# A change to a kernel

A Trainium2 kernel in Tile for eight cores. Each change is traced through the code before it is run; then its result is given, and at the end why.

## The inputs

From the reference program:

~~~python
kernel_name = 'mk_xattn_ffn_d1_seqx_r8_02c0a2'
~~~

The reference program's inputs, by name, type and shape, before any split over the cores:

~~~text
x: bfloat16 [4, 256, 128]
ctx_512: bfloat16 [4, 64, 64]
L0_xattn_Wk: bfloat16 [128, 128]
L0_xattn_bk: bfloat16 [128]
L0_xattn_Wq: bfloat16 [128, 128]
L0_xattn_bq: bfloat16 [128]
L0_xattn_Wv: bfloat16 [128, 128]
L0_xattn_bv: bfloat16 [128]
L0_xattn_Wck: bfloat16 [64, 128]
L0_xattn_bck: bfloat16 [128]
L0_xattn_Wcq: bfloat16 [128, 128]
L0_xattn_bcq: bfloat16 [128]
L0_xattn_Wcv: bfloat16 [64, 128]
L0_xattn_bcv: bfloat16 [128]
L0_xattn_Wp: bfloat16 [128, 128]
L0_xattn_bp: bfloat16 [128]
L0_ffn_Wr: bfloat16 [128, 32]
L0_ffn_br: bfloat16 [32]
L0_ffn_Wg_s: bfloat16 [128, 64]
L0_ffn_bg_s: bfloat16 [64]
L0_ffn_Wu_s: bfloat16 [128, 64]
L0_ffn_bu_s: bfloat16 [64]
L0_ffn_Wd_s: bfloat16 [64, 128]
L0_ffn_bd_s: bfloat16 [128]
L0_ffn_Wg: bfloat16 [32, 128, 64]
L0_ffn_bg: bfloat16 [32, 64]
L0_ffn_Wu: bfloat16 [32, 128, 64]
L0_ffn_bu: bfloat16 [32, 64]
L0_ffn_Wd: bfloat16 [32, 64, 128]
L0_ffn_bd: bfloat16 [32, 128]
~~~

## The kernel

This version passes the check below.

~~~python
import ml_dtypes
import numpy as np
from concourse import bass, mybir
from concourse.libnrt import PhysicalAddress, get_dma_mask_from_physical
from concourse.replica_groups import logical_to_physical_core_id
ACT = mybir.ActivationFunctionType
ALU = mybir.AluOpType
AX = mybir.AxisListType
BF = mybir.dt.bfloat16
F32 = mybir.dt.float32
NE = 8
EPS = 1e-5
P_ = "L0_xattn_"
F_ = "L0_ffn_"
def input_shard_spec():
    batch = ("core_a", "core_b")
    return {"x": (batch, None, None), "ctx_512": (batch, None, None)}
def parity_table():
    t = np.zeros((8, 128, 320), np.float32)
    for r in range(8):
        a = r % 2
        t[r, :, 0:128] = np.eye(128) * (1 - a)
        t[r, :, 128:256] = np.eye(128) * a
        pp, q = np.arange(64)[:, None], np.arange(64)[None, :]
        t[r, 0:64, 256:320] = pp <= q
        t[r, 64:128, 256:320] = pp <= q - (1 - a)
    return t.astype(ml_dtypes.bfloat16)
def static_table():
    t = np.zeros((128, 132), np.float32)
    t[:, 0:128] = np.eye(128)
    for hh in range(4):
        t[:, 128 + hh] = (np.arange(128) % 32) // 8 == hh
    return t.astype(ml_dtypes.bfloat16)
def chunk_table():
    t = np.zeros((128, 2, 4, 128), np.float32)
    for c in range(4):
        for z in range(2):
            for kk in range(4):
                t[32 * (2 * (c % 2) + z) + 16 * z + 4 * c + kk, c // 2, kk, :] = 1
    return t.reshape(128, 1024).astype(ml_dtypes.bfloat16)
def kernel(tc, ins, outs):
    nc = tc.nc
    PE, V, A, G, SP = nc.tensor, nc.vector, nc.scalar, nc.gpsimd, nc.sync
    out = outs[0]
    ptab = nc.inline_tensor(parity_table(), name="ptab")
    stab = nc.inline_tensor(static_table(), name="stab")
    ctab = nc.inline_tensor(chunk_table(), name="ctab")
    X, F = (lambda n: ins[P_ + n]), (lambda n: ins[F_ + n])
    with (
        tc.sbuf_pool(name="w", bufs=1) as wp,
        tc.psum_pool(name="ps", bufs=1) as ps,
        tc.manual_schedule(),
    ):
        def sb(shape, name, dt=BF):
            return wp.tile(shape, dt, name=name)
        def pt(bank, shape, name, dt=F32):
            return ps.tile(shape, dt, name=name, offset=2048 * bank)
        def load(eng, src, shape, name):
            t = sb(shape, name)
            eng.dma_start(out=t[:], in_=src)
            return t
        def mm(o, l, r, start=True, stop=True, **kw):
            return PE.matmul(o, lhsT=l, rhs=r, start=start, stop=stop, **kw)
        def acc(o, l, r, start=False):
            mm(o, l, r, start, True, skip_group_check=True)
        ones = sb([128, 128], "ones")
        V.memset(ones[:], 1.0)
        ctx = sb([128, 128], "ctx")
        V.memset(ctx[:], 0.0)
        rows = sb([128, 1312], "rows")
        V.memset(rows[:, 0:512], 0.0)
        V.memset(rows[:, 512:1312], 0.0)
        wc2 = sb([128, 2, 128], "wc2")
        V.memset(wc2[64:128], 0.0)
        wgu = sb([128, 2, 128], "wgu")
        V.memset(wgu[:, :, 64:128], 0.0)
        wds = sb([128, 128], "wds")
        V.memset(wds[64:128], 0.0)
        x_sb = load(SP, ins["x"][0].rearrange("(p a) c -> p a c", a=2), [128, 2, 128], "x_sb")
        A.preload_act_table_set("abs_reciprocal_sqrt_and_small")
        pid = A.partition_id()
        ct = load(A, ptab[bass.ds(pid, 1), :, :].rearrange("o p f -> p (o f)"), [128, 320], "ct")
        wcq = load(A, X("Wcq")[:, :], [128, 128], "wcq")
        SP.dma_start(out=ctx[0:64, 0:64], in_=ins["ctx_512"][0])
        st = load(SP, stab[:, :], [128, 132], "st")
        wq = load(SP, X("Wq")[:, :], [128, 128], "wq")
        wk = load(SP, X("Wk")[:, :], [128, 128], "wk")
        SP.dma_start(out=wc2[0:64, 0, :], in_=X("Wck")[:, :])
        wv = load(SP, X("Wv")[:, :], [128, 128], "wv")
        SP.dma_start(out=wc2[0:64, 1, :], in_=X("Wcv")[:, :])
        wpj = load(SP, X("Wp")[:, :], [128, 128], "wpj")
        R = {}
        off = 0
        for n, k in [(P_ + "bq", 128), (P_ + "bk", 128), (P_ + "bcq", 128), (P_ + "bck", 128),
                     (P_ + "bv", 128), (P_ + "bcv", 128), (P_ + "bp", 128),
                     (F_ + "bg_s", 128), (F_ + "bu_s", 128), (F_ + "bd_s", 128), (F_ + "br", 32)]:
            R[n] = rows[:, off : off + k]
            off += k
        def load_row(n):
            k = ins[n].shape[0]
            G.dma_start(out=R[n][0:1, 0:k], in_=ins[n].rearrange("(o n) -> o n", o=1))
        for n in ("bq", "bk", "bcq", "bck", "bv", "bcv", "bp"):
            load_row(P_ + n)
        bgu = sb([128, 2, 16], "bgu")
        for z, n in enumerate(("bg", "bu")):
            SP.dma_start(out=bgu[:, z, :], in_=F(n).rearrange("e i -> (e i)").rearrange("(p k) -> p k", k=16))
        for n in ("br", "bg_s", "bu_s", "bd_s"):
            load_row(F_ + n)
        bd4 = sb([128, 128], "bd4")
        G.dma_start(out=bd4[:], in_=F("bd")[:, :].unsqueeze(1).to_broadcast([32, 4, 128]))
        s2 = load(SP, ctab[:, :], [128, 1024], "s2")
        wg = sb([128, 32, 64], "wg")
        wu = sb([128, 32, 64], "wu")
        for t, n in ((wg, "Wg"), (wu, "Wu")):
            for e in range(0, 32, 16):
                SP.dma_start(out=t[:, e : e + 16, :], in_=F(n)[e : e + 16].rearrange("e c i -> c e i"))
        wr = load(SP, F("Wr")[:, :], [128, 32], "wr")
        SP.dma_start(out=wgu[:, 0, 0:64], in_=F("Wg_s")[:, :])
        SP.dma_start(out=wgu[:, 1, 0:64], in_=F("Wu_s")[:, :])
        SP.dma_start(out=wds[0:64, :], in_=F("Wd_s")[:, :])
        wd = load(SP, F("Wd").rearrange("e i c -> (e i) c").rearrange("(p k) c -> p k c", k=16), [128, 16, 128], "wd")
        every = sb([128, 8, 128], "every")
        G.memset(every[:], 0.0)
        G.tensor_scalar(bd4[:], bd4[:], 0.25, None, op0=ALU.mult)
        ident = st[:, 0:128]
        hm = st[:, 128:132]
        S0, S1 = ct[:, 0:128], ct[:, 128:256]
        mask = ct[:, 256:320]
        epst = sb([128, 1], "epst", F32)
        V.memset(epst[:], EPS)
        P = sb([128, 16, 4, 64], "P")
        Pc = sb([128, 16, 64], "Pc")
        va = sb([128, 2, 16, 9], "va")
        vca = sb([128, 8, 2, 9], "vca")
        V.memset(va[:, :, :, 8:9], 1.0)
        V.memset(vca[:], 0.0)
        V.memset(vca[0:64, :, 0, 8:9], 1.0)
        V.memset(vca[64:128, :, 1, 8:9], 1.0)
        st6 = sb([128, 2, 6], "st6", F32)
        mv = sb([128, 2, 2], "mv", F32)
        for a in range(2):
            V.bn_stats(st6[:, a, :], x_sb[:, a, :])
        for a in range(2):
            V.bn_aggr(mv[:, a, :], st6[:, a, :])
        rstd = sb([128, 2], "rstd", F32)
        A.activation(rstd[:], mv[:, :, 1], ACT.Abs_reciprocal_sqrt, bias=epst[:])
        A.preload_act_table_set("exp_and_others")
        xn = sb([128, 2, 128], "xn")
        for a in range(2):
            V.tensor_scalar(xn[:, a, :], x_sb[:, a, :], mv[:, a, 0:1], rstd[:, a : a + 1], op0=ALU.subtract, op1=ALU.mult)
        def warm(t, n, k, fresh=False):
            for i in range(n):
                acc(t[:, 512 - k : 512], ones[:], ones[:, 0:1].to_broadcast([128, k]), fresh and i == 0)
        w0 = pt(3, [128, 512], "w0")
        warm(w0, 7, 512, True)
        ctp = pt(5, [128, 128], "ctp", BF)
        PE.transpose(ctp[:], ctx[:], ident)
        ctxT = sb([128, 2, 64], "ctxT")
        A.copy(ctxT[:], ctp[:, 0:64].unsqueeze(1).to_broadcast([128, 2, 64]))
        hmf = sb([128, 1], "hmf", F32)
        V.tensor_copy(hmf[:], hm[:, 3:4])
        qp = pt(0, [128, 128], "qp")
        qp2 = pt(2, [128, 128], "qp2")
        kp = [pt(1, [128, 2, 64], "kp0"), pt(4, [128, 2, 64], "kp1")]
        mm(qp[:], R[P_ + "bq"], ones[:], True, False)
        mm(qp2[:], R[P_ + "bq"], ones[:], True, False)
        for j in range(2):
            acc(kp[j][:].rearrange("p a b -> p (a b)"), R[P_ + "bk"], ones[:], True)
        xop = pt(6, [128, 128], "xop")
        xhp = pt(7, [128, 128], "xhp")
        mm(xop[:], xn[:, 0, :], S0, True, False)
        mm(xop[:], xn[:, 1, :], S1, False, True)
        mm(xhp[:], xn[:, 0, :], S1, True, False)
        mm(xhp[:], xn[:, 1, :], S0, False, True)
        xo = sb([128, 128], "xo")
        xh = sb([128, 128], "xh")
        V.tensor_copy(xo[:], xop[:])
        A.copy(xh[:], xhp[:])
        mm(qp[:], wq[:], xo[:], False, True)
        mm(qp2[:], wq[:], xo[:], False, True)
        qcp = pt(6, [128, 128], "qcp")
        for j in range(2):
            acc(kp[j][:, 0, :], wk[:], xo[:, 64 * j : 64 * j + 64])
            acc(kp[j][:, 1, :], wk[:], xh[:, 64 * j : 64 * j + 64])
        mm(qcp[:], R[P_ + "bcq"], ones[:], True, False)
        mm(qcp[:], wcq[:], xo[:], False, True)
        kcp = pt(7, [128, 64], "kcp")
        mm(kcp[:], R[P_ + "bck"], ones[:, 0:64], True, False)
        mm(kcp[:], wc2[:, 0, :], ctxT[:, 0, :], False, True)
        qbd = sb([128, 4, 128], "qbd")
        V.tensor_tensor(qbd[:, 0:3], qp[:].unsqueeze(1).to_broadcast([128, 3, 128]),
                        hm[:, 0:3].unsqueeze(2).to_broadcast([128, 3, 128]), op=ALU.mult)
        A.activation(qbd[:, 3, :], qp2[:], ACT.Copy, scale=hmf[:])
        kT = sb([128, 256], "kT")
        A.copy(kT[:, 0:128], kp[0][:].rearrange("p a b -> p (a b)"))
        V.tensor_copy(kT[:, 128:256], kp[1][:].rearrange("p a b -> p (a b)"))
        qcT = sb([128, 128], "qcT")
        A.copy(qcT[:], qcp[:])
        kcbd = sb([128, 4, 64], "kcbd")
        V.tensor_tensor(kcbd[:], kcp[:].unsqueeze(1).to_broadcast([128, 4, 64]),
                        hm.unsqueeze(2).to_broadcast([128, 4, 64]), op=ALU.mult)
        xall = sb([128, 2, 2, 64], "xall")
        V.tensor_copy(xall[:, :, 0, :], xo[:].rearrange("p (j q) -> p j q", j=2))
        V.tensor_copy(xall[:, :, 1, :], xh[:].rearrange("p (j q) -> p j q", j=2))
        bT = sb([128, 128], "bT")
        V.memset(P[:, :, 2, :], 0.0)
        scale = float(np.float32(1.0 / np.sqrt(8)))
        def rows_of(g):
            return slice(32 * g, 32 * g + 32)
        def banks(tiles, g):
            return tiles[g // 2][:, 512 * (g % 2) : 512 * (g % 2) + 512].rearrange("p (h s q) -> p h s q", h=4, s=2)
        def scores_b(half):
            for g in (2 * half, 2 * half + 1):
                mm(banks(sB, g)[:, :, 0, :], kT[rows_of(g), 0:128], qbd[rows_of(g), :, 64:128])
            for j in range(2):
                for g in (2 * half, 2 * half + 1):
                    mm(banks(sB, g)[:, 2 * j : 2 * j + 2, 1, :],
                       kcbd[rows_of(g), 2 * j : 2 * j + 2, :].rearrange("p a b -> p (a b)"), qcT[rows_of(g), :])
        sA = [pt(2, [128, 1024], "sA0"), pt(4, [128, 1024], "sA1")]
        for g in range(4):
            mm(banks(sA, g)[:, :, 0, :], kT[rows_of(g), 0:128], qbd[rows_of(g), :, 0:64])
        for g in range(4):
            mm(banks(sA, g)[:, :, 1, :], kT[rows_of(g), 128:256], qbd[rows_of(g), :, 64:128])
        sB = [pt(0, [128, 1024], "sB0"), pt(2, [128, 1024], "sB1")]
        scores_b(0)
        vp = pt(6, [128, 512], "vp")
        for j in range(2):
            v = vp[:, 128 * j : 128 * j + 128]
            acc(v, ones[:], R[P_ + "bv"], j == 0)
            acc(v, xall[:, j, :, :].rearrange("p a b -> p (a b)"), wv[:])
        warm(vp, 4, 256)
        vcp = pt(7, [128, 128], "vcp")
        mm(vcp[:], ones[:], R[P_ + "bcv"], True, False)
        mm(vcp[:], ctxT[:].rearrange("p a b -> p (a b)"), wc2[:, 1, :], False, True)
        for half in range(2):
            A.activation(P[:, 8 * half : 8 * half + 8, 0:4:3, :],
                         sA[half][:].rearrange("p (h s q) -> p h s q", h=8, s=2), ACT.Exp, scale=scale)
        def mask_mul(half):
            pv = P[:, 8 * half : 8 * half + 8, 0:4:3, :]
            V.tensor_tensor(pv, pv, mask.unsqueeze(1).unsqueeze(1).to_broadcast([128, 8, 2, 64]), op=ALU.mult)
        mask_mul(0)
        V.tensor_copy(va[:, :, :, 0:8], vp[:, 0:256].rearrange("p (j h d) -> p j h d", j=2, h=16))
        for half in range(2):
            pr = slice(64 * half, 64 * half + 64)
            V.tensor_copy(vca[pr, :, half, 0:8], vcp[pr, :].rearrange("p (j two d) -> p j two d", j=8, two=2)[:, :, half, :])
        bg4 = sb([128, 4, 32], "bg4")
        V.tensor_copy(bg4[:], bgu[:].rearrange("p z k -> p (z k)").unsqueeze(1).to_broadcast([128, 4, 32]))
        mask_mul(1)
        scores_b(1)
        for half in range(2):
            sv = sB[half][:].rearrange("p (h s q) -> p h s q", h=8, s=2)
            hs = slice(8 * half, 8 * half + 8)
            A.activation(P[:, hs, 1, :], sv[:, :, 0, :], ACT.Exp, scale=scale)
            A.activation(Pc[:, hs, :], sv[:, :, 1, :], ACT.Exp, scale=scale)
        fin = sb([128, 128], "fin")
        def sums_in_range(rec):
            t1 = sb([128, 32], "t1")
            t2 = sb([128, 32], "t2")
            cnt = sb([128, 1], "cnt", F32)
            junk = sb([128, 32], "junk", F32)
            r = rec[:].rearrange("p a b -> p (a b)")
            V.tensor_scalar(t1[:], r, 1e-30, None, op0=ALU.is_ge)
            V.scalar_tensor_tensor(t2[:], r, 1e25, t1[:], op0=ALU.is_le, op1=ALU.mult)
            cp = pt(0, [128, 32], "cp")
            mm(cp[:], ones[:], t2[:])
            A.activation(junk[:], cp[:], ACT.Copy, accum_out=cnt[:])
            return cnt
        def attend_and_finish(checked):
            ysf = pt(6, [128, 16, 9], "ysf")
            ycr = pt(5, [128, 16, 9], "ycr")
            x1p = pt(7, [128, 512], "x1p")
            def pv_second(half):
                for h in range(8 * half, 8 * half + 8):
                    acc(ysf[:, h, :], P[:, h, 2:4, :].rearrange("p a b -> p (a b)"), va[:, 1, h, :], h == 0)
            def pv_first(half):
                for h in range(8 * half, 8 * half + 8):
                    acc(ysf[:, h, :], P[:, h, 0:2, :].rearrange("p a b -> p (a b)"), va[:, 0, h, :])
            def pv_cross(half):
                for pr in range(4 * half, 4 * half + 4):
                    acc(ycr[:, 2 * pr : 2 * pr + 2, :].rearrange("p a b -> p (a b)"),
                        Pc[:, 2 * pr : 2 * pr + 2, :].rearrange("p a b -> p (a b)"),
                        vca[:, pr, :, :].rearrange("p a b -> p (a b)"), pr == 0)
            pv_second(0)
            pv_first(0)
            acc(x1p[:, 0:128], S0, x_sb[:, 0, :], True)
            acc(x1p[:, 0:128], S1, x_sb[:, 1, :])
            acc(x1p[:, 0:128], ones[:], R[P_ + "bp"])
            if checked:
                btp = pt(4, [128, 128], "btp")
                mm(btp[:], bg4[:].rearrange("p a b -> p (a b)"), ident)
                V.tensor_copy(bT[:], btp[:])
            warm(x1p, 2, 256)
            pv_cross(0)
            pv_second(1)
            warm(x1p, 2, 256)
            pv_first(1)
            warm(x1p, 2, 256)
            pv_cross(1)
            rec = sb([128, 2, 16], "rec", F32)
            yn = sb([128, 2, 16, 8], "yn")
            for z, y in enumerate((ysf, ycr)):
                V.reciprocal(rec[:, z, :], y[:, :, 8])
                V.tensor_tensor(yn[:, z], y[:, :, 0:8], rec[:, z, :].unsqueeze(2).to_broadcast([128, 16, 8]), op=ALU.mult)
            cnt = unsafe = None
            gp, up = {}, {}
            def bias(cs):
                for c in cs:
                    gp[c] = pt((4, 2, 0, 4)[c], [128, 512], "g%d" % c)
                    up[c] = pt((5, 3, 1, 5)[c], [128, 512], "u%d" % c)
                    for z, t in enumerate((gp[c], up[c])):
                        r = 2 * (c % 2) + z
                        acc(t[:], bT[32 * r : 32 * r + 32, :], s2[32 * r : 32 * r + 32, 512 * (c // 2) : 512 * (c // 2) + 512], True)
            bias((1,))
            ytp = pt(6, [128, 128], "ytp")
            mm(ytp[:], yn[:, 0].rearrange("p a b -> p (a b)"), ident, True, False)
            bias((0,))
            mm(ytp[:], yn[:, 1].rearrange("p a b -> p (a b)"), ident, False, True)
            if checked:
                cnt = sums_in_range(rec)
            warm(x1p, 1, 256)
            yT = sb([128, 128], "yT")
            V.tensor_copy(yT[:], ytp[:])
            acc(x1p[:, 0:128], yT[:], wpj[:])
            bias((2,))
            s6 = sb([128, 6], "s6", F32)
            mv2 = sb([128, 2], "mv2", F32)
            V.bn_stats(s6[:], x1p[:, 0:128])
            V.bn_aggr(mv2[:], s6[:])
            rs2 = sb([128, 1], "rs2", F32)
            A.activation(rs2[:], mv2[:, 1:2], ACT.Abs_reciprocal_sqrt, bias=epst[:])
            A.preload_act_table_set("silu_and_others")
            x1c = sb([128, 128], "x1c")
            V.tensor_scalar(x1c[:], x1p[:, 0:128], mv2[:, 0:1], None, op0=ALU.subtract)
            dg = sb([128, 128], "dg")
            V.tensor_scalar(dg[:], ident, rs2[:], None, op0=ALU.mult)
            xt2 = pt(6, [128, 512], "xt2")
            warm(xt2, 6, 256, True)
            mm(xt2[:, 0:128], x1c[:], dg[:])
            xT = sb([128, 128], "xT")
            V.tensor_copy(xT[:], xt2[:, 0:128])
            wgf = wg[:].rearrange("p e i -> p (e i)").rearrange("p (q k) -> p k q", k=16)
            wuf = wu[:].rearrange("p e i -> p (e i)").rearrange("p (q k) -> p k q", k=16)
            sil = sb([128, 16, 128], "sil")
            su = sb([128, 16, 128], "su")
            act = sb([128, 16, 128], "act")
            def fl(z, c):
                return z[:, 4 * c : 4 * c + 4, :].rearrange("p a b -> p (a b)")
            def gate(c):
                for kk in range(4):
                    acc(gp[c][:, 128 * kk : 128 * kk + 128], wgf[:, 4 * c + kk, :], xT[:])
            def upp(c):
                for kk in range(4):
                    acc(up[c][:, 128 * kk : 128 * kk + 128], wuf[:, 4 * c + kk, :], xT[:])
            def silu(c):
                A.activation(fl(sil, c), gp[c][:], ACT.Silu)
            def su_mul(c):
                V.tensor_tensor(fl(su, c), fl(sil, c), up[c][:], op=ALU.mult)
            lg = x1p[:, 128:160]
            acc(lg, ones[:], R[F_ + "br"])
            acc(lg, xT[:], wr[:])
            lg2 = pt(6, [128, 32], "lg2")
            acc(lg2[:], ones[:], R[F_ + "br"], True)
            acc(lg2[:], xT[:], wr[:])
            top = sb([128, 8], "top", F32)
            V.max(top[:], lg)
            rest = sb([128, 32], "rest", F32)
            V.match_replace(rest[:], top[:], lg, -3.0e38)
            sel = sb([128, 32], "sel", F32)
            V.tensor_scalar(sel[:], rest[:], -1.0e38, None, op0=ALU.is_le)
            th = sb([128, 32], "th", F32)
            A.activation(th[:], lg2[:], ACT.Tanh, scale=0.5)
            wun = sb([128, 32, 4], "wun")
            ssum = sb([128, 1], "ssum", F32)
            V.scalar_tensor_tensor(wun[:], th[:].unsqueeze(2).to_broadcast([128, 32, 4]), 1.0,
                                   sel[:].unsqueeze(2).to_broadcast([128, 32, 4]), op0=ALU.add, op1=ALU.mult)
            uc = sb([128, 16, 128], "uc")
            def copy_up(c):
                A.copy(fl(uc, c), up[c][:])
            def su_fast(c):
                V.tensor_tensor(fl(su, c), fl(sil, c), fl(uc, c), op=ALU.mult)
            def w_mul(c):
                V.tensor_tensor(act[:, 4 * c : 4 * c + 4, :], su[:, 4 * c : 4 * c + 4, :],
                                wbc[:].unsqueeze(1).to_broadcast([128, 4, 128]), op=ALU.mult)
            gate(0)
            silu(0)
            upp(0)
            gate(1)
            silu(1)
            upp(1)
            copy_up(1)
            gate(2)
            wtp = pt(6, [128, 128], "wtp", BF)
            PE.transpose(wtp[:], wun[:].rearrange("p a b -> p (a b)"), ident)
            upp(2)
            silu(2)
            copy_up(2)
            su_mul(0)
            wbc = sb([128, 128], "wbc")
            V.tensor_copy(wbc[:], wtp[:])
            bias((3,))
            gate(3)
            silu(3)
            upp(3)
            shp = pt(6, [128, 256], "shp")
            acc(shp[:, 0:128], R[F_ + "bg_s"], ones[:], True)
            acc(shp[:, 128:256], R[F_ + "bu_s"], ones[:])
            acc(shp[:, 0:128], wgu[:, 0, :], xT[:])
            acc(shp[:, 128:256], wgu[:, 1, :], xT[:])
            ssil = sb([128, 128], "ssil")
            A.activation(ssil[:], shp[:, 0:128], ACT.Silu)
            sjunk = sb([128, 32], "sjunk", F32)
            A.activation(sjunk[:], wun[:, :, 0], ACT.Copy, accum_out=ssum[:])
            (G if checked else V).tensor_scalar(ssum[:], ssum[:], 2e-9, None, op0=ALU.add)
            w_mul(0)
            su_fast(1)
            w_mul(1)
            if checked:
                unsafe = nc.values_load(
                    cnt[0:1, :].bitcast(mybir.dt.int32),
                    engines=[mybir.EngineType.PE, mybir.EngineType.Activation, mybir.EngineType.DVE],
                    skip_runtime_bounds_check_because="only compared, never an address")
            su_fast(2)
            su_mul(3)
            w_mul(2)
            sact = sb([128, 128], "sact")
            V.tensor_tensor(sact[:], ssil[:], shp[:, 128:256], op=ALU.mult)
            w_mul(3)
            rinv = sb([128, 1], "rinv", F32)
            V.reciprocal(rinv[:], ssum[:])
            rp = pt(2, [128, 128], "rp")
            acc(rp[:], wbc[:], bd4[:], True)
            def down(c):
                for k in range(4 * c, 4 * c + 4):
                    acc(rp[:], act[:, k, :], wd[:, k, :])
            acc(x1p[:, 0:128], ones[:], R[F_ + "bd_s"])
            down(0)
            down(1)
            down(2)
            acc(x1p[:, 0:128], sact[:], wds[:])
            base = sb([128, 128], "base", F32)
            A.copy(base[:], x1p[:, 0:128])
            down(3)
            V.scalar_tensor_tensor(fin[:], rp[:], rinv[:], base[:], op0=ALU.mult, op1=ALU.add)
            return unsafe
        unsafe = attend_and_finish(True)
        with tc.If(unsafe != 0x45800000):
            mdup = sb([128, 2, 64], "mdup")
            V.tensor_copy(mdup[:], mask.unsqueeze(1).to_broadcast([128, 2, 64]))
            mtp = pt(0, [128, 128], "mtp")
            mm(mtp[:], mdup[:].rearrange("p a b -> p (a b)"), ident)
            madd = sb([128, 2, 128], "madd", F32)
            BIG = 1e38
            V.memset(madd[0:64, 1, :], -BIG)
            V.memset(madd[64:128, 0, :], 0.0)
            V.tensor_scalar(madd[0:64, 0, :], mtp[0:64], -1.0, BIG, op0=ALU.add, op1=ALU.mult)
            V.tensor_scalar(madd[64:128, 1, :], mtp[64:128], -1.0, BIG, op0=ALU.add, op1=ALU.mult)
            sm = sb([128, 4, 320], "sm", F32)
            mx = sb([128, 2, 4], "mx", F32)
            pb = sb([128, 4, 256], "pb")
            pcb = sb([128, 4, 64], "pcb")
            A.preload_act_table_set("exp_and_others")
            for g in range(4):
                r = rows_of(g)
                sp = pt(0, [128, 4, 256], "sp")
                sc = pt(2, [128, 4, 64], "sc")
                for hh in range(4):
                    mm(sp[:, hh, :], qbd[r, hh, :], kT[r, :])
                mm(sc[:].rearrange("p a b -> p (a b)"), qcT[r, :], kcbd[r].rearrange("p a b -> p (a b)"))
                V.tensor_tensor(sm[:, :, 0:256], sp[:],
                                madd[:].rearrange("p a b -> p (a b)").unsqueeze(1).to_broadcast([128, 4, 256]), op=ALU.add)
                V.reduce_max(mx[:, 0, :], sm[:, :, 0:256], axis=AX.X)
                V.reduce_max(mx[:, 1, :], sc[:], axis=AX.X)
                V.tensor_tensor(sm[:, :, 0:256], sm[:, :, 0:256],
                                mx[:, 0, :].unsqueeze(2).to_broadcast([128, 4, 256]), op=ALU.subtract)
                V.tensor_tensor(sm[:, :, 256:320], sc[:], mx[:, 1, :].unsqueeze(2).to_broadcast([128, 4, 64]), op=ALU.subtract)
                A.activation(pb[:], sm[:, :, 0:256], ACT.Exp, scale=scale)
                A.activation(pcb[:], sm[:, :, 256:320], ACT.Exp, scale=scale)
                tp = pt(3, [128, 4, 2, 128], "tp", BF)
                tcr = pt(4, [128, 4, 64], "tcr", BF)
                for hh in range(4):
                    for j in range(2):
                        PE.transpose(tp[:, hh, j, :], pb[:, hh, 128 * j : 128 * j + 128], ident)
                for j in range(2):
                    PE.transpose(tcr[:, 2 * j : 2 * j + 2, :].rearrange("p a b -> p (a b)"),
                                 pcb[:, 2 * j : 2 * j + 2, :].rearrange("p a b -> p (a b)"), ident)
                hs = slice(4 * g, 4 * g + 4)
                V.tensor_copy(P[:, hs, 0:2, :].rearrange("p h a b -> p h (a b)"), tp[:, :, 0, :])
                V.tensor_copy(P[:, hs, 3, :], tp[:, :, 1, 64:128])
                V.tensor_copy(Pc[:, hs, :], tcr[:])
            attend_and_finish(False)
        with tc.collective(replica_groups=[list(range(8))], shared_outs=[every[:]], sems=1) as cc:
            (recv,) = cc.sems
            for arm in tc.SwitchCoreId([mybir.EngineType.Pool]):
                me = arm.logical % 8
                root = logical_to_physical_core_id(arm.logical - me, arm.node_id_4)
                pa = PhysicalAddress.from_phys(root, node_id=arm.node_id_4)
                full = get_dma_mask_from_physical(arm.pa.phys, root)
                bits = [b for b in range(16) if full >> b & 1]
                cc.remote_dma(every[:, me, :], fin[:], remote_sem=recv, pid=pa.pnc, routing_id=pa.rid,
                              dma_engine_mask=sum(1 << b for b in bits[:NE]))
                if me == 0:
                    cc.wait_inc(recv, 8 * NE, acquire=[every[:]])
        SP.dma_start(out=out.rearrange("b (p a) c -> p b (a c)", a=2),
                     in_=every[:].rearrange("p (b a) c -> p b (a c)", a=2))
~~~

## The check

Each version is built for the chip and then run in the instruction-level simulator with its race detector on. The run must end, and the outputs must be finite and agree with the reference within bounds. A version can fail by a data race, a semaphore race, a deadlock, NaN or inf, wrong values, a read of memory that it has not written, or a refusal by the build. The simulator fills memory that was never written with NaN and refuses most reads of bytes that still belong to an earlier tile. Tile gives a tile its slot at its first write; tiles of one tag take their slots in the order in which the code first writes them, while other ready work may be reordered; a deadlock over slots is found when the kernel is built.

## Change 1, to the kernel above

~~~diff
--- before.py
+++ after.py
@@ -152,7 +152,7 @@
             for i in range(n):
                 acc(t[:, 512 - k : 512], ones[:], ones[:, 0:1].to_broadcast([128, k]), fresh and i == 0)
         w0 = pt(3, [128, 512], "w0")
-        warm(w0, 7, 512, True)
+        warm(w0, 6, 512, True)
         ctp = pt(5, [128, 128], "ctp", BF)
         PE.transpose(ctp[:], ctx[:], ident)
         ctxT = sb([128, 2, 64], "ctxT")
@@ -252,6 +252,7 @@
             hs = slice(8 * half, 8 * half + 8)
             A.activation(P[:, hs, 1, :], sv[:, :, 0, :], ACT.Exp, scale=scale)
             A.activation(Pc[:, hs, :], sv[:, :, 1, :], ACT.Exp, scale=scale)
+        A.preload_act_table_set("abs_reciprocal_sqrt_and_small")
         fin = sb([128, 128], "fin")
         def sums_in_range(rec):
             t1 = sb([128, 32], "t1")
@@ -261,7 +262,7 @@
             r = rec[:].rearrange("p a b -> p (a b)")
             V.tensor_scalar(t1[:], r, 1e-30, None, op0=ALU.is_ge)
             V.scalar_tensor_tensor(t2[:], r, 1e25, t1[:], op0=ALU.is_le, op1=ALU.mult)
-            cp = pt(0, [128, 32], "cp")
+            cp = pt(4, [128, 32], "cp")
             mm(cp[:], ones[:], t2[:])
             A.activation(junk[:], cp[:], ACT.Copy, accum_out=cnt[:])
             return cnt
@@ -289,12 +290,11 @@
                 btp = pt(4, [128, 128], "btp")
                 mm(btp[:], bg4[:].rearrange("p a b -> p (a b)"), ident)
                 V.tensor_copy(bT[:], btp[:])
+            pv_cross(0)
             warm(x1p, 2, 256)
-            pv_cross(0)
             pv_second(1)
-            warm(x1p, 2, 256)
             pv_first(1)
-            warm(x1p, 2, 256)
+            warm(x1p, 1, 256)
             pv_cross(1)
             rec = sb([128, 2, 16], "rec", F32)
             yn = sb([128, 2, 16, 8], "yn")
@@ -310,10 +310,11 @@
                     for z, t in enumerate((gp[c], up[c])):
                         r = 2 * (c % 2) + z
                         acc(t[:], bT[32 * r : 32 * r + 32, :], s2[32 * r : 32 * r + 32, 512 * (c // 2) : 512 * (c // 2) + 512], True)
-            bias((1,))
+            bias((2,))
+            warm(x1p, 1, 256)
             ytp = pt(6, [128, 128], "ytp")
             mm(ytp[:], yn[:, 0].rearrange("p a b -> p (a b)"), ident, True, False)
-            bias((0,))
+            warm(x1p, 1, 256)
             mm(ytp[:], yn[:, 1].rearrange("p a b -> p (a b)"), ident, False, True)
             if checked:
                 cnt = sums_in_range(rec)
@@ -321,7 +322,7 @@
             yT = sb([128, 128], "yT")
             V.tensor_copy(yT[:], ytp[:])
             acc(x1p[:, 0:128], yT[:], wpj[:])
-            bias((2,))
+            bias((0, 1))
             s6 = sb([128, 6], "s6", F32)
             mv2 = sb([128, 2], "mv2", F32)
             V.bn_stats(s6[:], x1p[:, 0:128])
@@ -378,8 +379,8 @@
                 A.copy(fl(uc, c), up[c][:])
             def su_fast(c):
                 V.tensor_tensor(fl(su, c), fl(sil, c), fl(uc, c), op=ALU.mult)
-            def w_mul(c):
-                V.tensor_tensor(act[:, 4 * c : 4 * c + 4, :], su[:, 4 * c : 4 * c + 4, :],
+            def w_mul(c, eng=V):
+                eng.tensor_tensor(act[:, 4 * c : 4 * c + 4, :], su[:, 4 * c : 4 * c + 4, :],
                                 wbc[:].unsqueeze(1).to_broadcast([128, 4, 128]), op=ALU.mult)
             gate(0)
             silu(0)
@@ -411,7 +412,7 @@
             sjunk = sb([128, 32], "sjunk", F32)
             A.activation(sjunk[:], wun[:, :, 0], ACT.Copy, accum_out=ssum[:])
             (G if checked else V).tensor_scalar(ssum[:], ssum[:], 2e-9, None, op0=ALU.add)
-            w_mul(0)
+            w_mul(0, G if checked else V)
             su_fast(1)
             w_mul(1)
             if checked:
~~~

### Trace

1. Hunks in order.
   - `warm(w0, 6, 512, True)`: one matmul fewer in bank 3.
   - A new `A.preload_act_table_set("abs_reciprocal_sqrt_and_small")` after the four score Exps of half B.
   - `cp` moves from bank 0 to bank 4.
   - `pv_cross(0)` moves ahead of a `warm(x1p, 2, 256)`. The next warm goes and the last one shrinks to 1. Banks 5 and 7.
   - `bias((1,))` becomes `bias((2,))` (banks 0, 1) plus a warm on bank 7. `bias((0,))` becomes a warm.
   - `bias((2,))` becomes `bias((0, 1))` (banks 4, 5, 2, 3).
   - `w_mul` gains an engine argument. `w_mul(0, G if checked else V)` puts one multiply over `su`, `wbc`, `act` on GpSimd in the first call only.

2. Does the shorter `w0` leave anything unread or uninitialised? `w0` is never read. Its first matmul has `fresh and i == 0`, so it starts the bank at i=0, and trips 1 to 5 accumulate. The next owner of bank 3 is `sA0` (banks 2, 3), which waits for `w0` to be released. It only ends sooner.

3. Could the new table load pull Exp's table away too early? The schedule is manual, so ACT keeps code order. The Exps of `sA` and of `sB` all stand above the new line. The next ACT work is `A.activation(junk[:], cp[:], ACT.Copy, accum_out=cnt[:])`, and then `rs2` with `Abs_reciprocal_sqrt`. The Trainium skill's ScalarE page says cheap functions such as copy are filler in every set, so Copy stays valid, and `rs2` is in the named set, the same name as the preload near the top. After `rs2` the code loads `silu_and_others`. In the If branch `exp_and_others` is loaded again before its Exps. The branch's `rs2` has no explicit load, but that line is untouched, and the same page says a pass puts a load before any activation that needs one.

4. Bank 4, owners in code order: `sA1` (4, 5), `btp`, `cp`, `gp[0]`, `gp[3]`. `btp` is read by `V.tensor_copy(bT[:], btp[:])` well before `cp`. Would `gp[0]` be live when `cp` is written? In the old order `bias((0,))` came before `sums_in_range`, and that would have clashed. In the new order `bias((0, 1))` comes after `acc(x1p[:, 0:128], yT[:], wpj[:])`, which is after `cnt = sums_in_range(rec)`. So `cp` is written, read by ACT, released, and only then does the start matmul of `gp[0]` take the bank. The two hunks fit together.

5. Can that ordering close a cycle? PE runs: second `ytp` matmul, `cp` matmul (waits for `t2` on DVE), warm, `wpj` matmul (waits for `yT`), bias 0 (waits for ACT's read of `cp`). DVE runs: both reciprocals and `yn`, then `t1`, `t2`, then `yT` (waits for `ytp`). ACT runs junk after `cp`. Each wait points at an instruction earlier in code order, so no cycle forms.

6. Bank 5: `sA1`, then `ycr`, `up[0]`, `up[3]`. `ycr` is last read by the z=1 trip of the `yn` loop. `up[0]` starts after that in code order, and PE has already waited for `yn[:, 1]` through the second `ytp` matmul. Closed by `mm(ytp[:], yn[:, 1]...`.

7. Banks 0 and 1: `sB0`, then `gp[2]`, `up[2]`. The first Exp pair of half B reads `sB0`, and `bias((2,))` comes much later. `gp[2]` and `up[2]` live until `silu(2)` and `copy_up(2)`. Does anything else claim 0 or 1 between? `cp` no longer does. In the If branch `mtp` and `sp` (4096 bytes, banks 0 and 1) follow the last reads of `gp[2]` and `up[2]`. In the second call `sp` has been read by DVE before `bias((2,))`. Closed.

8. Banks 2 and 3: `sB1`, then `gp[1]`, `up[1]`, then `rp` on 2. `sB1` is read by the second half's Exps. `rp` starts after `silu(1)`. In the branch `sc` (2) and `tp` (3) are read by DVE before the second `bias((0, 1))`. Nothing overlaps.

9. Row tiles: for c=2, r is 0 and 1, into banks 0 and 1. For c=0, r is 0, 1 into 4, 5; for c=1, r is 2, 3 into 2, 3. The skill's PSUM page warns that different row tiles may not write one bank at the same time. Here each of the six matmuls has its own bank, and the full-row matmuls next to them (warm on bank 7, later on 6) use others. The full-row `cp` matmul shares bank 4 with r=0, but ACT's read stands between them. `bT` is written by DVE before any bias and `s2` by its DMA.

10. Do the changed warms disturb `x1p`? The start is `acc(x1p[:, 0:128], S0, x_sb[:, 0, :], True)`, ahead of `pv_cross(0)` and every warm. Warms touch columns 256 to 511 without start. Columns 0 to 127 keep accumulating. The logits' columns 128 to 159 are still clear, so the `br` matmul overwrites there. The new warm between the two `ytp` matmuls is in bank 7, so it cannot clear the bits of `ytp` in bank 6. `bn_stats` follows all of these.

11. `pv_cross(0)` earlier: it reads `Pc` half 0 and `vca`, and starts `ycr` at `pr == 0`. `pv_cross(1)` has no start. `Pc` comes from an Exp already issued. The sum does not change.

12. Is `w_mul(0, G)` legal and ordered? `su`, `wbc` and `act` are all `sb` tiles, so no PSUM operand reaches GpSimd, and partitions are 0 to 127 throughout. The operands are bf16 and the op is a plain multiply with a stride-0 broadcast. `su_mul(0)` and the copy into `wbc` precede it on DVE, and Tile makes the cross-engine wait. Could Pool's preceding instruction matter? That writes `ssum`, which this one does not read. `down(0)` reads `act[:, 0:4]` on PE and waits for GpSimd. DVE writes columns 4 and up, so the bytes are disjoint. The shared port costs time only.

13. Inside the If, `unsafe` is loaded for PE, ACT and DVE alone. A GpSimd instruction there would be without the value, but `G if checked else V` yields V, and the other calls default to V. The second `act`, `su`, `wbc` tiles reuse the slots, so DVE may wait on GpSimd's first use. That GpSimd work lies before the branch and waits for nothing within it, so the wait ends. The second `ssum` already had the same kind of wait, on ACT.

14. `cnt` still sums 32 columns of 128, giving 4096.0, which is 0x45800000. Moving `cp` changes no value.

15. Weighing: every moved bank owner follows the last reader of the old one. The riskiest new access is `cp` in bank 4, closed by `bias((0, 1))` standing after `sums_in_range`. Next is GpSimd's multiply, closed by its SBUF-only operands and the `checked` test. The forecast is that the version should pass.

Verdict before the run: it passes the check (chance of passing: 89 in 100).

### Result

The version passed the check.

## Why change 1 passed

A near version deadlocked:

~~~text
concourse.bass_interp.DeadlockException: Deadlock detected!
Tile cp_375 (needed by I-376, InstMatmult from kernel.py::63) is waiting for a slot of tag 'offset=0 bytes=2048 bufs=1 align_bytes=32' of pool 'ps' (bufs=1); all of that tag's slots are held by g2_360.
If the tiles on a line above must be live at the same time, raise bufs= for their tag or give some of them another tag.
If tiles on the same bytes must be live at the same time, give one of them other bytes, for example with offset= or a larger ring window.
Core 0, ins I-377, InstActivation from kernel.py::267 deadlocked waiting for instruction I-376, InstMatmult from kernel.py::63 to complete in instruction I-377
[cut]
~~~

From that version to this one:

~~~diff
--- before.py
+++ after.py
@@ -263,5 +263,5 @@
             V.tensor_scalar(t1[:], r, 1e-30, None, op0=ALU.is_ge)
             V.scalar_tensor_tensor(t2[:], r, 1e25, t1[:], op0=ALU.is_le, op1=ALU.mult)
-            cp = pt(0, [128, 32], "cp")
+            cp = pt(4, [128, 32], "cp")
             mm(cp[:], ones[:], t2[:])
             A.activation(junk[:], cp[:], ACT.Copy, accum_out=cnt[:])
~~~

The place most likely to break is PSUM ownership around `sums_in_range`. The change starts `bias((2,))` before it, and `gp[c] = pt((4, 2, 0, 4)[c], ...)` puts g2 in bank 0, where it stays until `silu(2)`, far later in code order.

The near version kept `cp = pt(0, [128, 32], "cp")`. Its message names that clash: `cp_375`, needed by matmul I-376, waits for a slot of tag 'offset=0 bytes=2048 ...' whose slots "are held by g2_360"; I-377, an activation from line 267, which by the hunk's numbering is the `junk` Copy, waits for I-376. In manual order `silu(2)`, the reader that would free g2, stands behind the `junk` Copy on ACT, and the `gate(2)` matmuls that it needs stand behind the `cp` matmul on PE, so neither engine can move. The rule, from the message, is that tiles on the same bytes with one slot cannot be live together.

`cp = pt(4, ...)` prevents it. Bank 4's earlier owner `btp` has been read by `V.tensor_copy(bT[:], btp[:])`, and its next owner g0 starts in `bias((0, 1))`, which the change places after `cnt = sums_in_range(rec)` and the `yT` matmul. In the kernel before the change `cp` could use bank 0, because `bias((2,))` came after `sums_in_range`. A Tile deadlock at build gives no program, so nothing of the near version reaches a chip.

The trace in hindsight. The forecast was right. Steps 4 and 7 decided it: step 4 finds `cp` read before g0 takes bank 4, and step 7 notes of banks 0 and 1 that "`cp` no longer does" claim them. Four owner lists are short. Step 4's "owners in code order: `sA1` (4, 5), `btp`, `cp`, `gp[0]`, `gp[3]`" omits `kp1` before them and `tcr` in the If branch. Step 6's "`sA1`, then `ycr`, `up[0]`, `up[3]`" omits `ctp` at the start. Step 7's list for banks 0 and 1 omits `qp` and `kp0` before `sB0`, and step 8's for banks 2 and 3 omits `w0`, `qp2` and `sA0` before `sB1`. None of these changes the ordering around `cp`. Step 10's closing remark that `bn_stats` "follows all of these" holds for the warms, but the `br` matmul named there comes after `bn_stats`. The pass settles for the checker the doubts over a wait cycle in step 5 and the GpSimd multiply in steps 12 and 13; a chip run is not run. Step 3 rests in part on an unprinted load for `rs2` in the branch.

To carry over. When an accumulation that fills a fixed PSUM bank is started earlier, list every tile on the same bytes (a 4096-byte tile covers two banks) that is now written between that start and its last read, and check that none needs the bank in manual order.
